# A change to a kernel

A Trainium2 kernel in raw Bass. Each change is traced through the code before it is run; then its result is given, and at the end why.

## The inputs

The reference program's inputs, by name, type and shape:

~~~text
L0_attn_x: float32 [2, 1024, 512]
L0_attn_Wq: float32 [512, 512]
L0_attn_bq: float32 [512]
L0_attn_Bq: float32 [16, 512]
L0_attn_Aq: float32 [512, 16]
L0_attn_Wk: float32 [512, 512]
L0_attn_bk: float32 [512]
L0_attn_Bk: float32 [16, 512]
L0_attn_Ak: float32 [512, 16]
L0_attn_Wv: float32 [512, 512]
L0_attn_bv: float32 [512]
L0_attn_Bv: float32 [16, 512]
L0_attn_Av: float32 [512, 16]
L0_attn_Wo: float32 [512, 512]
L0_attn_bo: float32 [512]
L0_attn_Bo: float32 [16, 512]
L0_attn_Ao: float32 [512, 16]
L0_ffn_Wg: float32 [512, 8]
L0_ffn_W1: float32 [8, 512, 704]
L0_ffn_W3: float32 [8, 512, 704]
L0_ffn_W2: float32 [8, 704, 512]
L0_ffn_sw1: float32 [512, 704]
L0_ffn_sw3: float32 [512, 704]
L0_ffn_sw2: float32 [704, 512]
~~~

## The kernel

This version passes the check below. Parts that the changes do not touch are left out, as marked.

~~~python
from contextlib import ExitStack
import concourse.bass as bass
from concourse import mybir
F32 = mybir.dt.float32
FR = mybir.dt.float32r
BF16 = mybir.dt.bfloat16
U32 = mybir.dt.uint32
ACT = mybir.ActivationFunctionType
ALU = mybir.AluOpType
AX = mybir.AxisListType
P = 128
B, L, D = 2, 1024, 512
T = B * L
NT = T // P
DC = D // P
HEADS = 16
HD = D // HEADS
HG = P // HD
NG = HEADS // HG
RANK = 16
LORA = 8.0 / RANK
SCALE = float(HD) ** -0.5
HALF = 512
# ... lines 24 to 29 stand in the diff
EPS = 1e-5
W_ORDER = (2, 1, 0, 3)
RSTACK = 80
SPLIT = ((0, 0), (0, 1), (1, 0))
class Arena:
    def __init__(self, nc, start, end):
        self.nc, self.at, self.end = nc, start, end
    def __call__(self, name, shape, dt):
        size = mybir.dt.size(dt)
        for n in shape[1:]:
            size *= n
        t = self.nc.alloc_sbuf_tensor_at(name, shape, dt, offset=self.at)
        self.at += (size + 31) // 32 * 32
        assert self.at <= self.end, (name, self.at, self.end)
        return t
class Chain:
    def __init__(self, eng, sem, base=0):
        self.eng, self.sem, self.base, self.k = eng, sem, base, 0
# ... lines 48 to 51 left out
RING = 4
# ... lines 53 to 77 left out
HALVES = 4 * NG
ZERO_HALVES = (2, 6)
SUMS = [7] * (HALVES - 3) + [6, 7, 6]
# ... lines 81 to 86 left out
V_FIRST = 11
FIRST_ORDER = "AAAAB xx WWWW B V x WW V x WW B V x WW V x WW V x B V x V V".replace(" ", "")
# ... lines 89 to 118 left out
        self.first = isinstance(g, int) and g == 0 and h == 0
# ... lines 120 to 123 left out
        before = len(PRO_USES) if self.first else n_uses(h + 3, last and h > 0)
        self.before = before
# ... lines 126 to 155 left out
def emit(nc, ctx, x, W, bias, bo, Bm, Am, Wg, W1, W3, W2, sw1, sw3, sw2, out):
    sems = {}
    def sem(name):
        if name not in sems:
            sems[name] = ctx.enter_context(nc.semaphore(name))
        return sems[name]
    bank = [ctx.enter_context(nc.psum_tensor(f"bank{i}", [P, 512], F32))[:] for i in range(8)]
    work, score_bank = bank[0:WORK], bank[WORK:WORK + SCORE]
    pj, ov, dn = bank[5:8]
# ... lines 165 to 172 stand in the diff
    v_rows = v_d.rearrange("(t p) d -> p t d", p=P)
    attn_cols = [attn_d[s].rearrange("(c p) t -> p c t", p=P) for s in range(2)]
    keep = Arena(nc, (nc.sbuf_base + 31) // 32 * 32, nc.sbuf_usable_end)
    xT = [keep(f"xT{s}", [P, DC, T], FR) for s in ("hi", "lo")]
    ident = keep("ident", [P, P], F32)
    ones32 = keep("ones32", [P, HD], F32)
    zeros = keep("zeros", [P, D // 8], F32)
    region = keep.at
    V_BYTES = KC * P * 4
    att = Arena(nc, region, nc.sbuf_usable_end)
# ... lines 183 to 185 left out
    Wsl = att("Wsl", [P, 2, 2, DC, P], FR)
    V = [att(f"V{i}", [P, KC, P], F32) for i in range(2)]
    small_at = att.at
    bcol = att("bcol", [P, 2], F32)
    mx = [att(f"mx{i}", [P, 16, 2], F32) for i in range(2)]
# ... lines 191 to 194 left out
    overlay = att.at
# ... lines 196 to 198 left out
    sum_at = att.at - RING * HG * HALF * 4
    psum = att("psum", [P, HG, HALF], F32)
    stp = Arena(nc, overlay, att.at)
    w_raw = [stp(f"w_raw{i}", [P, DC, D], F32) for i in range(2)]
# ... lines 203 to 205 left out
    w_stage = [[stp(f"w_stage{i}{s}", [P, D], FR) for s in ("hi", "lo")] for i in range(2)]
    wv = [stp(f"wv{s}", [P, DC, D], FR) for s in ("hi", "lo")]
    bv_bc = stp("bv_bc", [P, D], F32)
    v_sb = [stp(f"v_sb{i}", [P, D], F32) for i in range(2)]
    bs = stp("bs", [P, 4, D], FR)
    as_ = stp("as_", [P, 4, D], FR)
    spare = Arena(nc, small_at - V_BYTES * 2 - 2 * DC * DC * P * 2 - 4 * L * 4, small_at)
    w_stage += [[spare(f"w_stage{i}{s}", [P, D], FR) for s in ("hi", "lo")] for i in (2, 3)]
    raw = Arena(nc, region, small_at)
    lora_c = raw("lora_c", [P, 4, DC, RANK], F32)
# ... lines 216 to 236 stand in the diff
    sidx = mid("sidx", [P, NT], U32)
# ... lines 238 to 251 stand in the diff
    wgp = gate("wgp", [P, DC, P], FR)
    lgT = gate("lgT", [2 * E, T], F32)
    ffn = Arena(nc, freed, early_end)
    w2 = [ffn(f"w2{s}", [P, FC, D], FR) for s in ("hi", "lo")]
# ... lines 256 to 262 stand in the diff
            return (score_bank + work)[i % (SCORE + WORK)]
# ... lines 264 to 274 stand in the diff
        return (k % 4, k // 4) if n < 3 else (k % 2, 2 + (k - 2 * DC) // 2)
    def x1_bank(t):
        return bank[(2, 3, 5, 6, 7)[t % 5] if t < NT // 2 else (2, 3, 5)[t % 3]]
    def o_bank(t):
        return pj if t < NT // 2 else bank[(0, 1, 4)[t % 3]]
    def cols(i, j):
        return bass.ds(i * 512 + j * P, P)
    def slot_cols(k, j):
        return slice(k * CAP + j * P, k * CAP + (j + 1) * P)
    def up_cols(wd, c):
        return wd.rearrange("(c p) h -> p c h", p=P)[:, :, c * P:min((c + 1) * P, F)]
    @block.sync
# ... lines 287 to 301 stand in the diff
                    sp.wait_ge(sem("x_t"), t - 7)
                sp.dma_start(xin[t % 8][:], x_rows[t * P:(t + 1) * P, :]).then_inc(sem(f"x_ld{t % 8}"), 16)
        def store_w(n):
            for dc in range(DC):
                i, _ = staged(n, dc)
# ... lines 307 to 319 stand in the diff
        load_w(2)
        load_x(6, 8)
        store_w(1)
        def load_part(m, c):
            for s in range(2):
                sp.dma_start(f32(Wsl[:, m, s]), wt_d[m, s][:, :, bass.ds(c, P)]).then_inc(sem("qk"[m] + "_ld"), 16)
# ... lines 326 to 331 stand in the diff
            sp.dma_start(V[b][:], v_rows[:, b * KC:(b + 1) * KC, bass.ds(c, P)]).then_inc(sem(f"v_ld{b}"), 16)
        def stack(b, m, pair):
            dst, parts = ((Qs[b], (0, 1, 0)), (Ks[b], (0, 0, 1)))[m]
            for hh in (2 * pair, 2 * pair + 1):
                for r, s in enumerate(parts):
                    sp.dma_start(f32(dst[32 * r:32 * r + 32, hh, :]),
                                 f32(plane[m][s][32 * hh:32 * hh + 32, :])).then_inc(sem(f"{'qk'[m]}_stack_{pair}"), 16)
        def put_mrow(b, hf, need):
            sp.wait_ge(sem("wk_done"), need)
            for hh in range(HG):
# ... lines 342 to 346 left out
        def stack_unit(b, k_need, q_need, v=None):
# ... lines 348 to 354 left out
                    load_slot(value((group + 1) * P))
                next_mrow(v)
# ... lines 357 to 370 stand in the diff
        for i in range(2):
            sp.wait_ge(sem(f"v_st{i}"), 16 * NT // 4)
# ... lines 373 to 376 left out
        def half(v):
# ... lines 378 to 398 left out
            if not v.first:
# ... lines 400 to 404 left out
            if v.n in ZERO_HALVES:
                clear(ZERO_HALVES.index(v.n))
# ... lines 407 to 416 stand in the diff
                    sp.wait_ge(sem(f"{m}_stack_{pair}"), 2 * NG * 96)
            for i in range(2):
                sp.wait_ge(sem(f"w_st{i}"), 32 * 4)
            for s in range(2):
                sp.dma_start(f32(wo[s][:]), wt_d[3, s]).then_inc(sem("wo_ld"), 16)
# ... lines 422 to 424 left out
        def load_bo(v):
            sp.wait_ge(sem("pv_done"), v.halves(KC))
            sp.dma_start(bo_bc[:], bo.rearrange("(o d) -> o d", o=1).to_broadcast([P, D])).then_inc(sem("bo_ld"), 16)
            sp.dma_start(wg_raw[:], Wg.rearrange("(c p) e -> p c e", p=P)).then_inc(sem("wg_ld"), 16)
            sp.wait_ge(sem("st_full"), v.halves(HG * KC))
        def load_at(t):
# ... lines 431 to 434 left out
            for s in range(2):
                sp.dma_start(f32(at[t % 4][s][:]), attn_cols[s][:, :, t * P:(t + 1) * P]).then_inc(sem(f"at_ld{t % 4}"), 16)
        def load_xr(t):
            if t >= 4:
                sp.wait_ge(sem("y_done"), t - 3)
            sp.dma_start(xr[t % 4][:], x_rows[t * P:(t + 1) * P, :]).then_inc(sem(f"xr_ld{t % 4}"), 16)
        def store(v):
# ... lines 442 to 444 left out
            for s, part in enumerate((f32(attn_hi[:]), attn_sb[hf][:])):
                sp.dma_start(attn_d[s][bass.ds(r, P), b * L + hf * HALF:b * L + (hf + 1) * HALF],
                             part).then_inc(sem(f"at_st{hf}"), 16)
# ... lines 448 to 482 left out
        def load_slots(e):
            for j in range(2):
# ... lines 485 to 492 stand in the diff
        for i in range(4):
# ... lines 494 to 502 stand in the diff
            ee = value(e)
            load_set(*expert_weights(ee), e * FC + FC, in_set)
# ... lines 505 to 508 left out
        for t in range(NT):
# ... lines 510 to 513 left out
            sp.dma_start(out_rows[t * P:(t + 1) * P, :], rows(t)).then_inc(sem("out_st"), 16)
        sp.wait_ge(sem("out_st"), 16 * NT)
    @block.gpsimd
    def _(po):
        po.memset(ident[:], 0.0).then_inc(sem("blank"), 1)
        po.memset(ones32[:], 1.0).then_inc(sem("const"), 1)
        po.memset(zeros[:], 0.0).then_inc(sem("zeros"), 1)
        po.wait_ge(sem("blank"), 1)
        po.affine_select(out=ident[:], in_=ident[:], compare_op=ALU.not_equal, fill=1.0, base=0,
                         pattern=[[-1, P]], channel_multiplier=1).then_inc(sem("const"), 1)
        def store_v(t):
            po.wait_ge(sem("v_done"), t + 1)
            po.dma_start(v_d[t * P:(t + 1) * P, :], v_sb[t % 2][:]).then_inc(sem(f"v_st{t % 2}"), 16)
# ... lines 527 to 533 stand in the diff
            if w == "a":
                store_v(t)
                t += 1
        for i in range(2):
            po.wait_ge(sem(f"w_st{i}"), 32 * 4)
        po.memset(f32(Ks[1][96:97, :, :]), 1.0).then_inc(sem("ks_ones"), 1)
        po.wait_ge(sem("ks_ones"), 2)
        def sums(n):
            if n:
                po.wait_ge(sem("den_done"), n)
            for kc in range(1, SUMS[n]):
                for p in range(2):
                    pr = slice(2 * p, 2 * p + 2)
                    po.wait_ge(sem("exp_done"), n * (HG * KC) + (HG * kc + 2 * p + 2))
# ... lines 548 to 551 left out
        def residual(t):
# ... lines 553 to 555 left out
            po.tensor_tensor(xr[t % 4][:], xr[t % 4][:], bo_bc[:], ALU.add).then_inc(sem("xb_rdy"), 1)
# ... lines 557 to 571 left out
        po.affine_select(out=tri[:], in_=tri[:], compare_op=ALU.is_ge, fill=0.0, base=0,
                         pattern=[[1, P]], channel_multiplier=-1).then_inc(sem("rt_const"), 1)
# ... lines 574 to 590 stand in the diff
                po.dma_start(oe_d[bass.ds(e * CAP + i * P, P), :], oe_sb[i][:]).then_inc(sem(f"oe_st{i}"), 16)
        with po.Fori(0, E) as e:
# ... lines 593 to 596 left out
        for t in range(NT):
            po.indirect_dma_start(out=rows(t), out_offset=None, in_=oe_d,
                                  in_offset=bass.IndirectOffsetOnAxis(ap=sidx[:, t:t + 1], axis=0),
                                  bounds_check=E * CAP - 1, oob_is_err=False,
                                  compute_op=ALU.add).then_inc(sem(f"all_added{t}"), 16)
    @block.tensor
    def _(pe):
        def split3(dst, lhs, rhs):
            for dc in range(DC):
                for k, (a, b) in enumerate(SPLIT):
# ... lines 607 to 609 left out
        def turn(dst, src):
            for c in range(DC):
                mm = nc.tensor.transpose(dst[:, c * P:(c + 1) * P], src[:, c * P:(c + 1) * P], ident[:])
# ... lines 613 to 620 stand in the diff
            mm.then_inc(sem("a_t"), 1)
        def weights(n, start=0, stop=DC):
# ... lines 623 to 634 stand in the diff
                mm = nc.tensor.matmul(dst, bs[0:RSTACK, m, dc * P:(dc + 1) * P], as_[0:RSTACK, m, :],
                                      start=False, stop=True)
                mm.then_inc(sem("w_mm"), 1)
        def turn_x(start, stop):
# ... lines 639 to 657 stand in the diff
            if DC - 1 in quarters:
                mm.then_inc(sem("v_mm"), 1)
        x, k, t = 0, 0, 0
        for w in FIRST_ORDER:
# ... lines 662 to 664 left out
            elif w == "W":
# ... lines 666 to 670 left out
        def project_unit(m, ph, b, quarters, n, ld_need):
            if 0 in quarters:
                pe.wait_ge(sem("qk"[m] + "_ld"), ld_need)
# ... lines 674 to 682 left out
        def use(j, kind, slot, nm_need):
            dst = work[j % WORK]
            if kind[0] == "smax":
                _, ahead, hh, qt, part = kind
# ... lines 687 to 694 left out
        for n, (m, ph) in enumerate(PRO_PROJ[:4]):
            if n == 0:
                pe.wait_ge(sem("w_lo"), 3 * DC)
# ... lines 698 to 702 left out
        n, piece, part, dc = 0, 0, 0, 0
# ... lines 704 to 723 left out
        pe.wait_ge(sem("ks_ones"), 1)
        pe.wait_ge(sem("w_lo"), 4 * DC)
        pe.wait_ge(sem("v_done"), NT)
        def score(v, i):
            kc, hh = i // HG, i % HG
            ring = SCORE + WORK if v.n == HALVES - 1 else SCORE
            if i >= ring:
                pe.wait_ge(sem("exp_done"), v.halves(HG * KC, i - ring + 1))
            elif i >= SCORE:
                pe.wait_ge(sem("wk_done"), v.number(0))
            elif not v.first:
                held = max(k for k in range(HG * KC) if k % SCORE == i)
                pe.wait_ge(sem("exp_done"), v.halves(HG * KC, held + 1 - HG * KC))
# ... lines 737 to 739 left out
        def values(v, kc):
            pe.wait_ge(sem("exp_done"), v.halves(HG * KC, HG * (kc + 1)))
# ... lines 742 to 745 left out
                    pe.wait_ge(sem("ov_read"), v.halves(1))
# ... lines 747 to 759 left out
        def late_sum(n, kc):
            pe.wait_ge(sem("exp_done"), n * (HG * KC) + HG * (kc + 1))
# ... lines 762 to 787 left out
        late = [(n, kc) for n in range(HALVES) for kc in range(SUMS[n], KC)]
        early = list(range(HALVES))
# ... lines 790 to 792 left out
                pe.wait_ge(sem("ks_ones"), 2)
# ... lines 794 to 862 left out
        def down(c, q, sets, width):
# ... lines 864 to 867 left out
            down_tiles(c, range(width // P)).then_inc(sem("used2"), 1)
        def turn_slots(e, banks):
            for j in range(2):
                pe.wait_ge(sem(f"xd_ld{j}"), e * 16 + 16)
                turn(banks[j], xdi[j]).then_inc(sem("xd_t"), 1)
# ... lines 873 to 899 left out
        nc.tensor.matmul(bank[7][:, P:2 * P], allone[:], choices, start=True, stop=True).then_inc(sem("rt_mm"), 1)
# ... lines 901 to 923 left out
        def expert(e, k, first=False, last=False):
            q, sets = e * FC + 2 * FC, e * FC + FC
            for c in range(1, FC):
                up_slots(c, e, k)
                if c == 1:
                    if first:
                        pe.wait_ge(sem("acc_done"), 8)
                    pe.wait_ge(sem("oe_rdy"), e * 2 + 2)
# ... lines 932 to 941 left out
        expert(0, 0, first=True)
# ... lines 943 to 947 left out
        for c in range(1, FC):
            up(c, q2, again, 512, tokens(2))
            if c == 1:
                pe.wait_ge(sem("oe_rdy"), 2 * E + 2)
# ... lines 952 to 972 left out
    def _(ac):
        ACTV = nc.scalar.activation
        ac.sem_inc(sem("oe_rdy"), 2)
        def turned(i, j, src, full, done):
            ac.wait_ge(sem(full[0]), i * 4 + (j + 1 + full[1]))
            ACTV(xT[0][:, :, cols(i, j)], src.rearrange("p (c n) -> p c n", c=DC), ACT.Identity).then_inc(sem(done), 1)
        def a_factor(n):
            ac.wait_ge(sem("a_t"), n + 1)
            ACTV(as_[0:RSTACK, W_ORDER[n]].rearrange("p (n c) -> p n c", c=DC),
                 a_bank(n)[0:RSTACK, :].rearrange("p (c n) -> p n c", c=DC), ACT.Copy, scale=LORA).then_inc(sem("a_ev"), 1)
        def b_factor(n):
            m = W_ORDER[n]
            ac.wait_ge(sem("b_ld" if n else "b_ld_first"), 16 * (RSTACK // RANK) * (3 if n else 1))
            ACTV(bs[0:RSTACK, m], lora_b[0:RSTACK, m], ACT.Identity).then_inc(sem("b_hi"), 1)
        def weights(n, start=0, stop=DC):
# ... lines 988 to 993 stand in the diff
                     ACT.Identity).then_inc(sem("w_hi"), 1)
# ... lines 995 to 1000 stand in the diff
        for w in FIRST_ORDER:
            if w == "A":
                a_factor(na)
                na += 1
            elif w == "B":
                b_factor(nb)
                nb += 1
            elif w == "x":
# ... lines 1009 to 1013 left out
        def plane_hi(m, ph, n, slot_need, stack_need):
            ac.wait_ge(sem("pj_full"), n)
            ac.wait_ge(sem("qk"[m] + "_ld"), slot_need)
            if stack_need is not None:
                for pair in range(HG // 2):
                    ac.wait_ge(sem(f"{'qk'[m]}_stack_{pair}"), stack_need)
            ACTV(plane[m][0][:, ph * HALF:(ph + 1) * HALF], pj, ACT.Identity,
                 bias=bcol[:, m:m + 1]).then_inc(sem("pl_hi"), 1)
# ... lines 1022 to 1024 left out
        i, dc = 4, 0
# ... lines 1026 to 1032 left out
        for i in range(2):
            ac.wait_ge(sem(f"w_st{i}"), 32 * 4)
            ac.wait_ge(sem(f"v_st{i}"), 16 * NT // 2)
        def half(v):
            done = 0
            for kc in range(KC):
# ... lines 1039 to 1045 left out
                for hh in range(HG):
                    i = HG * kc + hh
                    ac.wait_ge(sem("st_full"), v.halves(HG * KC, i + 1))
                    ACTV(prob[kc % RING][:, hh, :], score_at(v, i), ACT.Exp, scale=SCALE).then_inc(sem("exp_done"), 1)
# ... lines 1050 to 1059 left out
        def take_ov(v):
# ... lines 1061 to 1063 left out
            ACTV(attn_sb[hf][:], ov, ACT.Copy).then_inc(sem("ov_read"), 1)
        def split_hi(v):
# ... lines 1066 to 1068 left out
            ACTV(attn_hi[:], dn, ACT.Identity).then_inc(sem("attn_hi"), 1)
        def root(k, start, stop):
            ac.wait_ge(sem("ln_var"), k)
            ACTV(ln_s[:, start:stop], ln_v[:, start:stop], ACT.Sqrt).then_inc(sem("ln_root"), 1)
        def x1(k, start, stop):
            ac.wait_ge(sem("ln_shift"), k)
            for t in range(start, stop):
                ACTV(rows(t), rows(t), ACT.Identity, scale=ln_scale[:, t:t + 1],
                     bias=ln_shift[:, t:t + 1]).then_inc(sem("x1_rdy"), 1)
# ... lines 1078 to 1084 left out
        def wgp_split():
            ac.wait_ge(sem("wgp_zero"), 1)
            ac.wait_ge(sem("wg_ld"), 16)
            ACTV(wgp[:, :, 0:E], wg_raw[:], ACT.Identity).then_inc(sem("wgp_hi"), 1)
# ... lines 1089 to 1091 left out
        def take_logits(i):
            ac.wait_ge(sem("lg_full"), i + 1)
            ACTV(lgT[:, i * 512:(i + 1) * 512], bank[6 + i % 2][0:2 * E, :], ACT.Copy).then_inc(sem("lg_ev"), 1)
        def conv(kind, c, sets, need):
            if kind == 13:
# ... lines 1097 to 1099 left out
                ACTV(w13[c][0][:], raw13[c % 2][:, 0:1 + (c < FC - 1)], ACT.Identity).then_inc(sem("conv13_hi"), 1)
            else:
# ... lines 1102 to 1104 left out
                ACTV(w2[0][:, c], raw2[c % 2][:], ACT.Identity).then_inc(sem("conv2_hi"), 1)
        def step(c, q, width, last=False):
# ... lines 1107 to 1109 left out
            ACTV(sa[r][p0:P, 0:width], bank[2 * r][0:P - p0, 0:width], ACT.Silu).then_inc(sem("sa_rdy"), 1)
            ac.wait_ge(sem("h_done"), q + (c + 3))
            if not last:
                ac.wait_ge(sem("used2"), q + (c + 1))
            ACTV((last_hid if last else hid[r][0][:])[p0:P, 0:width], sa[r][p0:P, 0:width], ACT.Identity).then_inc(sem("hid_hi"), 1)
        def steps(q, width, own, ahead, between=None, slots=None, turned_after=3):
# ... lines 1116 to 1122 stand in the diff
                    conv(kind, cc, *own)
                for kind, cc in CONV_BEFORE.get(c, ()) if ahead else ():
                    conv(kind, cc, *ahead)
# ... lines 1126 to 1131 stand in the diff
        wgp_split()
        x1_hi(3, 8)
# ... lines 1134 to 1143 left out
        step(0, 0, 512)
        take_logits(2)
# ... lines 1146 to 1169 stand in the diff
            expert(h * 2, 0)
# ... lines 1171 to 1177 stand in the diff
                     bias=ln2_shift[:, t:t + 1]).then_inc(sem("out_rdy"), 1)
        def root2(k, start, stop):
            ac.wait_ge(sem("ln_var"), k)
            ACTV(ln2_s[:, start:stop], ln2_v[:, start:stop], ACT.Sqrt).then_inc(sem("ln_root"), 1)
# ... lines 1182 to 1192 left out
    def _(ve):
# ... lines 1194 to 1199 left out
        def turned(i, j, src, hi, lo):
            ve.wait_ge(sem(hi), i * 4 + (j + 1))
            TT(xT[1][:, :, cols(i, j)], src.rearrange("p (c n) -> p c n", c=DC), f32(xT[0][:, :, cols(i, j)]),
# ... lines 1203 to 1211 stand in the diff
            low = as_[64:64 + RANK, m].rearrange("p (n c) -> p n c", c=DC)
            nc.vector.scalar_tensor_tensor(out=low, in0=a_bank(n)[64:64 + RANK, :].rearrange("p (c n) -> p n c", c=DC),
                                           scalar=LORA, in1=f32(low), op0=ALU.mult,
                                           op1=ALU.subtract).then_inc(sem("a_lo"), 1)
        def b_factor(n):
            m = W_ORDER[n]
            ve.wait_ge(sem("b_hi"), n + 1)
            TT(bs[32:32 + RANK, m], lora_b[32:32 + RANK, m], f32(bs[32:32 + RANK, m]),
               ALU.subtract).then_inc(sem("b_lo"), 1)
        def weights(n, start=0, stop=DC):
            for dc in range(start, stop):
# ... lines 1223 to 1228 stand in the diff
        def turned_x(start, stop):
            for t in range(start, stop):
                turned(t // 4, t % 4, bank[t % 4], "x_hi", "x_lo")
        def make_v(t):
# ... lines 1233 to 1235 left out
            TT(v_sb[t % 2][:], bank[6 + t % 2], bv_bc[:], ALU.add).then_inc(sem("v_done"), 1)
        x, k, t, na, nb = 0, 0, 0, 0, 0
        for w in FIRST_ORDER:
# ... lines 1239 to 1255 left out
        def plane_lo(m, ph, n):
            part = slice(ph * HALF, (ph + 1) * HALF)
# ... lines 1258 to 1261 left out
        def use(kind, j, n, hf, stack_need):
            src = work[j % WORK]
            ve.wait_ge(sem("wk_full"), n)
            if kind[0] == "smax":
                _, ahead, hh, qt, part = kind
# ... lines 1267 to 1272 left out
            if kind == LAST_SMAX:
                ve.wait_ge(sem("wk_done"), n)
                RED(nm[:], mx[1 - hf][:], AX.X, ALU.max, negate=True).then_inc(sem("nm_rdy"), 1)
# ... lines 1276 to 1280 left out
        n, i, t, dc = 0, 4, V_FIRST, 0
# ... lines 1282 to 1315 left out
        def invert(v, start, stop):
            if start == 0:
                ve.wait_ge(sem("den_done"), v.halves(1))
            for q in range(start, stop):
                part = dn[:, q * P:(q + 1) * P]
                nc.vector.reciprocal(part, part).then_inc(sem("rden"), 1)
# ... lines 1322 to 1324 left out
            ve.wait_ge(sem("ov_read"), v.halves(1))
            TT(dn, attn_sb[hf][:], dn, ALU.mult).then_inc(sem("norm_done"), 1)
        def split_lo(v):
            ve.wait_ge(sem("attn_hi"), v.n)
            TT(attn_sb[1 - v.hf][:].bitcast(FR), dn, f32(attn_hi[:]), ALU.subtract).then_inc(sem("at_done"), 1)
        link = attention_norm = Chain(ve, sem("ln_chain"))
        def tile(t):
# ... lines 1332 to 1339 left out
            TT(rows(t), o_bank(t), xr[t % 4][:], ALU.add).then_inc(sem("y_done"), 1)
# ... lines 1341 to 1350 left out
        def scales(k, start, stop):
            r, tt, v, scale = (x[:, start:stop] for x in (ln_r, ln_t, ln_v, ln_scale))
# ... lines 1353 to 1383 left out
        def step(c, q, width, last=False):
# ... lines 1385 to 1387 left out
            TT(sa[r][p0:P, 0:width], gated[p0:P, 0:width], sa[r][p0:P, 0:width], ALU.mult).then_inc(sem("h_done"), 1)
            ve.wait_ge(sem("hid_hi"), q + (c + 1))
            high = last_hid if last else hid[r][0][:]
            rest = hid[r][1][:, 0:width] if c < FC - 1 else high[0:FTAIL, 0:width]
# ... lines 1392 to 1422 left out
        link = Chain(ve, sem("rt_chain"))
# ... lines 1424 to 1429 left out
        link(RED(r2["mx"][:], r3["lg"][:], AX.X, ALU.max))
        TT(r3["d"][:], r3["lg"][:], over_e(r2["mx"]), ALU.subtract).then_inc(sem("rt_d"), 1)
        ve.wait_ge(sem("rt_d"), 1)
        ve.wait_ge(sem("iota"), 1)
        link(nc.vector.scalar_tensor_tensor(out=r3["c"][:], in0=r3["d"][:], scalar=0.0, in1=r3["io"][:],
                                            op0=ALU.is_equal, op1=ALU.mult))
        link(RED(r2["em"][:], r3["c"][:], AX.X, ALU.min))
        link(TT(r3["oh"][:], r3["io"][:], over_e(r2["em"]), ALU.is_equal))
# ... lines 1438 to 1444 stand in the diff
        a, b = "s0", "s1"
        for k in (1, 2, 4, 8):
            nc.vector.tensor_copy(r3[b][:, 0:k, :], r3[a][:, 0:k, :])
            link(TT(r3[b][:, k:NT, :], r3[a][:, k:NT, :], r3[a][:, 0:NT - k, :], ALU.add))
            a, b = b, a
        TT(r3["c"][:], by_t(bank[7]), r3[a][:], ALU.add).then_inc(sem("pos_rdy"), 1)
        ve.wait_ge(sem("pos_rdy"), 1)
        link(TT(r3["c"][:], r3["c"][:], r3["oh"][:], ALU.mult))
        link(RED(r2["ps"][:], r3["c"][:], AX.X, ALU.add))
        link(TS(r2["keep"][:], r2["ps"][:], float(CAP), None, ALU.is_le))
        link(nc.vector.scalar_tensor_tensor(out=r2["flat"][:], in0=r2["em"][:], scalar=float(CAP), in1=r2["ps"][:],
                                            op0=ALU.mult, op1=ALU.add))
        link(TS(r2["t"][:], r2["keep"][:], -2.0 * E * CAP, 3.0 * E * CAP - 1.0, ALU.mult, ALU.add))
        link(TT(r2["t"][:], r2["t"][:], r2["flat"][:], ALU.add))
        nc.vector.tensor_copy(sidx[:], r2["t"][:]).then_inc(sem("routed"), 1)
        def slots_lo(e, k, banks):
            for j in range(2):
                ve.wait_ge(sem("xd_hi"), e * 2 + (j + 1))
                part = slot_cols(k, j)
                TT(xT[1][:, :, part], banks[j].rearrange("p (c n) -> p c n", c=DC), f32(xT[0][:, :, part]),
                   ALU.subtract).then_inc(sem("xd_lo"), 1)
        def steps(q, width, own, ahead, slots=None, turned_after=3):
            for c in range(FC):
                step(c, q, width)
                if c == turned_after and slots is not None:
                    slots_lo(*slots)
                for kind, cc in CONV_OWN.get(c, ()) if own is not None else ():
                    conv(kind, cc, own)
                for kind, cc in CONV_BEFORE.get(c, ()) if ahead is not None else ():
                    conv(kind, cc, ahead)
        def add_shared(i, q):
            ve.wait_ge(sem("used2"), q + (FC + 2))
            ve.wait_ge(sem(f"scat{i}"), 16 * 4)
            for j in range(4):
# ... lines 1479 to 1481 left out
                TT(rows(t), bank[4 + j], rows(t), ALU.add).then_inc(sem("acc_done"), 1)
# ... lines 1483 to 1488 left out
        steps(FC, 512, None, 1, slots=(0, 0, bank[0:2]), turned_after=FC - 1)
# ... lines 1490 to 1499 left out
        link = Chain(ve, sem("ln_chain"), attention_norm.k)
# ... lines 1501 to 1511 left out
        def scales2(k, start, stop):
            r, tt, v, scale = (x[:, start:stop] for x in (ln2_r, ln2_t, ln2_v, ln2_scale))
# ... lines 1514 to 1529 left out
        for t in range(12, NT):
# ... lines 1531 to 1533 left out
            TT(rows(t), bank[t - 8], rows(t), ALU.add).then_inc(sem("acc_done"), 1)
# ... lines 1535 to 1550 left out
def kernel(**inputs):
# ... lines 1552 to 1557 left out
    for name in _INS:
        a = _np.ascontiguousarray(inputs[name])
        arrays[f"in_{name}_dram"] = a
        args.append(nc.dram_tensor(f"in_{name}_dram", a.shape, _mybir.dt.from_np(a.dtype), kind="ExternalInput").ap())
    for i, (shape, dtype) in enumerate(_OUTS):
        dt = _mybir.dt.from_np(_np.dtype(dtype))
        args.append(nc.dram_tensor(f"out_{i}_dram", shape, dt, kind="ExternalOutput").ap())
# ... lines 1565 to 1567 left out
~~~

## The check

Each version is built for the chip and then run in the instruction-level simulator with its race detector on. The run must end, and the outputs must be finite and agree with the reference within bounds. A version can fail by a data race, a semaphore race, a deadlock, NaN or inf, wrong values, a read of memory that it has not written, or a refusal by the build. The simulator fills memory that was never written with NaN and refuses most reads of bytes that still belong to an earlier tile.

## Change 1, to the kernel above

~~~diff
--- before.py
+++ after.py
@@ -24,6 +24,7 @@
 KC = L // P
 E = 8
 CAP = T // E
+ROW = D + 2
 F = 704
 FC = 6
 FTAIL = F - 5 * P
@@ -165,8 +166,7 @@
     wt_d = nc.dram_tensor("wt_d", [4, 2, P, DC, D], F32).ap()
     v_d = nc.dram_tensor("v_d", [T, D], F32).ap()
     attn_d = nc.dram_tensor("attn_d", [2, D, T], F32).ap()
-    xd_d = nc.dram_tensor("xd_d", [E * CAP, D], F32).ap()
-    gate_d = nc.dram_tensor("gate_d", [E * CAP, 1], F32).ap()
+    xd_d = nc.dram_tensor("xd_d", [E * CAP, ROW], F32).ap()
     oe_d = nc.dram_tensor("oe_d", [E * CAP, D], F32).ap()
     x_rows = x.rearrange("b l d -> (b l) d")
     out_rows = out.rearrange("b l d -> (b l) d")
@@ -216,21 +216,25 @@
     lora_a = raw("lora_a", [P, 4, DC, 3, 2 * RANK], F32)
     lora_b = raw("lora_b", [P, 4, D], F32)
     early = Arena(nc, region, small_at - V_BYTES)
-    rows_a = early("rows_a", [P, NT // 2, D], F32)
+    rows_a = early("rows_a", [P, NT // 2, ROW], F32)
     freed = early.at
-    at = [[early(f"at{i}{s}", [P, DC, P], FR) for s in ("hi", "lo")] for i in range(4)]
-    wo = [early(f"wo{s}", [P, DC, D], FR) for s in ("hi", "lo")]
-    xr = [early(f"xr{i}", [P, D], F32) for i in range(4)]
-    early_end = early.at
-    bo_bc = early("bo_bc", [P, D], F32)
+    at = [[early(f"at{i}hi", [P, DC, P], FR)] for i in range(4)]
+    for i in range(3):
+        at[i].append(early(f"at{i}lo", [P, DC, P], FR))
     wg_raw = early("wg_raw", [P, DC, E], F32)
     st6 = early("st6", [P, NT, 6], F32)
     mv = early("mv", [P, NT, 2], F32)
     ln_v, ln_s, ln_r, ln_t, ln_scale, ln_shift = (early(f"ln_{n}", [P, NT], F32) for n in ("v", "s", "r", "t", "scale", "shift"))
+    early.at = region + 2 * HG * L * 4
+    wo = [early(f"wo{s}", [P, DC, D], FR) for s in ("hi", "lo")]
+    xr = [early(f"xr{i}", [P, D], F32) for i in range(4)]
+    at[3].append(early("at3lo", [P, DC, P], FR))
+    early_end = early.at
+    bo_bc = early("bo_bc", [P, D], F32)
     mid = Arena(nc, small_at - V_BYTES, overlay)
     raw2 = [mid(f"raw2_{i}", [P, D], F32) for i in range(2)]
     r3 = {n: mid(f"r3_{n}", [P, NT, E], F32) for n in ("lg", "d", "ex", "c", "oh", "s0", "s1", "io")}
-    r2 = {n: mid(f"r2_{n}", [P, NT], F32) for n in ("mx", "sm", "gate", "em", "ps", "keep", "flat", "t")}
+    r2 = {n: mid(f"r2_{n}", [P, NT], F32) for n in ("mx", "sm", "em", "ps", "keep", "flat", "t")}
     tri = mid("tri", [P, P], BF16)
     allone = mid("allone", [P, P], BF16)
     oh_bf = mid("oh_bf", [P, NT, E], BF16)
@@ -238,14 +242,15 @@
     st2 = mid("st2", [P, NT, 6], F32)
     mv2 = mid("mv2", [P, NT, 2], F32)
     ln2_v, ln2_s, ln2_r, ln2_t, ln2_scale, ln2_shift = (mid(f"ln2_{n}", [P, NT], F32) for n in ("v", "s", "r", "t", "scale", "shift"))
-    gate_sb = mid("gate_sb", [P, E * CAP // P], F32)
-    wide = Arena(nc, overlay, sum_at)
-    rows_b = wide("rows_b", [P, NT // 2, D], F32)
+    gate_sb = mid("gate_sb", [P, 4], F32)
+    wide = Arena(nc, overlay, sum_at + 4 * NT // 2 * (ROW - D))
+    rows_b = wide("rows_b", [P, NT // 2, ROW], F32)
     w13 = [[wide(f"w13_{c}{s}", [P, 2, DC, P], FR) for s in ("hi", "lo")] for c in range(2)]
-    late = Arena(nc, sum_at, nc.sbuf_usable_end)
+    late = Arena(nc, wide.at, nc.sbuf_usable_end)
     raw13 = [late(f"raw13_{i}", [P, 2, DC, P], F32) for i in range(2)]
     w13 += [[late(f"w13_{c}{s}", [P, 2, DC, P], FR) for s in ("hi", "lo")] for c in (2, 3)]
-    xdi = [late(f"xdi{i}", [P, D], F32) for i in range(2)]
+    xdi_pair = late("xdi", [P, 2, ROW], F32)
+    xdi = [xdi_pair[:, i] for i in range(2)]
     late_at = late.at
     w13 += [[late(f"w13_{c}{s}", [P, 2 if c < FC - 1 else 1, DC, P], FR) for s in ("hi", "lo")] for c in (4, 5)]
     gate = Arena(nc, late_at, late.at)
@@ -256,7 +261,7 @@
     sa = [ffn(f"sa{i}", [P, 512], F32) for i in range(2)]
     hid = [[ffn(f"hid{i}{s}", [P, 512], FR) for s in ("hi", "lo")] for i in range(2)]
     oe_sb = [ffn(f"oe_sb{i}", [P, D], F32) for i in range(2)]
-    last_hid = xdi[0][:].bitcast(FR)
+    last_hid = xdi[0][:, 0:D].bitcast(FR)
     block = ctx.enter_context(nc.Block())
     def score_at(v, i):
         if v.n == HALVES - 1:
@@ -264,11 +269,15 @@
         return score_bank[i % SCORE]
     def f32(ap):
         return ap.bitcast(F32)
+    def rows_gate(t):
+        return (rows_a if t < NT // 2 else rows_b)[:, t % (NT // 2)]
     def rows(t):
-        return (rows_a if t < NT // 2 else rows_b)[:, t % (NT // 2)]
+        return rows_gate(t)[:, 0:D]
     def a_bank(n):
         return bank[(7, 6, 3, 2)[n]]
     def w_bank(k):
+        if k < DC:
+            return bank[(4, 5, 3, 2)[k]]
         return bank[(4 if k < 3 * DC else WORK) + k % 2]
     def staged(n, dc):
         k = (n - 1) * DC + dc
@@ -287,15 +296,18 @@
     def _(sp):
         def value(e):
             return e if isinstance(e, int) else sp.snap(e)
-        for m in range(4):
-            sp.dma_start(lora_c[:, m], Am[m].rearrange("(p c) r -> p c r", c=DC)).then_inc(sem("lora_ld"), 16)
         def load_b(m):
             for r in range(0, RSTACK, RANK):
-                sp.dma_start(lora_b[r:r + RANK, m], Bm[m]).then_inc(sem("b_ld_first" if m == W_ORDER[0] else "b_ld"), 16)
+                sp.dma_start(lora_b[r:r + RANK, m], Bm[m]).then_inc(sem("b_ld"), 16)
         def load_w(n):
             if n >= 2:
                 sp.wait_ge(sem("w_mm"), DC * (n - 1))
-            sp.dma_start(w_raw[n % 2][:], W[W_ORDER[n]].rearrange("(c p) d -> p c d", p=P)).then_inc(sem(f"w_ld{n % 2}"), 16)
+            rows_w = W[W_ORDER[n]].rearrange("(c p) d -> p c d", p=P)
+            if n:
+                sp.dma_start(w_raw[n % 2][:], rows_w).then_inc(sem(f"w_ld{n % 2}"), 16)
+            else:
+                sp.dma_start(w_raw[0][:, :, 0:D // 2], rows_w[:, :, 0:D // 2]).then_inc(sem("w_ld_half"), 16)
+                sp.dma_start(w_raw[0][:, :, D // 2:D], rows_w[:, :, D // 2:D]).then_inc(sem("w_ld0"), 16)
         def load_x(start, stop):
             for t in range(start, stop):
                 if t >= 8:
@@ -307,13 +319,15 @@
                 sp.wait_ge(sem("w_lo"), n * DC + dc + 1)
                 for s in range(2):
                     sp.dma_start(wt_d[W_ORDER[n], s][:, dc, :], f32(w_stage[i][s][:])).then_inc(sem(f"w_st{i}"), 16)
-        load_b(W_ORDER[0])
         load_x(0, 1)
         load_w(0)
         load_x(1, 2)
         load_w(1)
         for m in W_ORDER[1:]:
             load_b(m)
+        for m in (1, 0):
+            sp.dma_start(bcol[:, m:m + 1],
+                         bias[m][0:P].rearrange("(p o) -> p o", o=1)).then_inc(sem("qk"[m] + "_ld"), 16)
         load_x(2, 4)
         sp.dma_start(bv_bc[:], bias[2].rearrange("(o d) -> o d", o=1).to_broadcast([P, D])).then_inc(sem("bv_ld"), 16)
         load_x(4, 6)
@@ -326,6 +340,8 @@
             sp.dma_start(bcol[:, m:m + 1],
                          bias[m][bass.ds(c, P)].rearrange("(p o) -> p o", o=1)).then_inc(sem("qk"[m] + "_ld"), 16)
         def load_slot(c):
+            for i in range(4):
+                sp.wait_ge(sem(f"w_st{i}"), 32 * 2)
             for m in (1, 0):
                 load_part(m, c)
         def load_v(b, c):
@@ -357,14 +373,8 @@
             stack(b, 1, 1)
             stack(b, 0, 1)
         load_x(8, 10)
-        for i in range(4):
-            sp.wait_ge(sem(f"w_st{i}"), 32)
-        load_part(1, 0)
         store_w(2)
         load_x(10, 12)
-        for i in range(4):
-            sp.wait_ge(sem(f"w_st{i}"), 32 * 2)
-        load_part(0, 0)
         load_x(12, 16)
         load_w(3)
         stack_unit(0, 2, 4)
@@ -407,10 +417,15 @@
         def clear(i):
             if i == 0:
                 sp.wait_ge(sem("zeros"), 1)
-                sp.dma_start(gate_d.rearrange("(p n) o -> p (n o)", p=P), zeros[:, 0:E * CAP // P]).then_inc(sem("gate_zero"), 16)
-            n = E * CAP // P // len(ZERO_HALVES)
-            sp.dma_start(xd_d.rearrange("(p n) (a b) -> p (n a) b", p=P, a=8)[:, i * n * 8:(i + 1) * n * 8, :],
-                         zeros[:].unsqueeze(1).to_broadcast([P, n * 8, D // 8])).then_inc(sem("xd_zero"), 16)
+            width = D // 8
+            total = E * CAP // P * ROW // width
+            n = total // len(ZERO_HALVES)
+            flat = xd_d.rearrange("(p n) d -> p (n d)", p=P)
+            sp.dma_start(flat[:, i * n * width:(i + 1) * n * width].rearrange("p (a b) -> p a b", b=width),
+                         zeros[:].unsqueeze(1).to_broadcast([P, n, width])).then_inc(sem("xd_zero"), 16)
+            if i == 0:
+                rest = flat[:, n * len(ZERO_HALVES) * width:]
+                sp.dma_start(rest, zeros[:, 0:rest.shape[1]]).then_inc(sem("xd_zero"), 16)
         def load_wo():
             for m in "qk":
                 for pair in range(HG // 2):
@@ -485,8 +500,8 @@
                 r = value(e * CAP + j * P)
                 if not (isinstance(e, int) and e == 0):
                     turned = value(e * 2 + (j - 1))
-                    sp.wait_ge(sem("xd_t"), turned)
-                sp.dma_start(xdi[j][:], xd_d[bass.ds(r, P), :]).then_inc(sem(f"xd_ld{j}"), 16)
+                    sp.wait_ge(sem("xd_hi"), turned)
+                sp.dma_start(xdi[j], xd_d[bass.ds(r, P), :]).then_inc(sem(f"xd_ld{j}"), 16)
         def expert_weights(e):
             return [w[bass.ds(e, 1)].rearrange("o a b -> (o a) b") for w in (W1, W3, W2)]
         load_set(W1[0], W3[0], W2[0], FC, in_set[:3])
@@ -494,9 +509,6 @@
             sp.wait_ge(sem(f"scat{i}"), 16 * 4)
         load_slots(0)
         load_set(W1[0], W3[0], W2[0], FC, in_set[3:])
-        sp.wait_ge(sem("gate_put"), 16 * NT)
-        sp.dma_start(gate_sb[:], gate_d.rearrange("(n p) o -> p (n o)", p=P),
-                     allow_slow_non_contiguous=True).then_inc(sem("gate_ld"), 16)
         load_slots(1)
         load_set(W1[0], W3[0], W2[0], FC, own)
         with sp.Fori(1, E - 1) as e:
@@ -527,7 +539,23 @@
         po.memset(lora_a[:], 0.0).then_inc(sem("as_zero"), 1)
         po.wait_ge(sem("as_zero"), 1)
         po.memset(f32(Ks[0][96:97, :, :]), 1.0).then_inc(sem("ks_ones"), 1)
-        for t in range(V_FIRST):
+        def slices(n, dc):
+            i, _ = staged(n, dc)
+            m = W_ORDER[n]
+            po.wait_ge(sem("w_lo"), n * DC + dc + 1)
+            for s in range(2):
+                po.tensor_copy(Wsl[:, m, s, dc], f32(w_stage[i][s][:, 0:P])).then_inc(sem("qk"[m] + "_ld"), 4)
+        po.wait_ge(sem("ks_ones"), 1)
+        t, k = 0, 0
+        for w in FIRST_ORDER:
+            if w == "V":
+                store_v(t)
+                t += 1
+            elif w == "W":
+                if k >= DC:
+                    slices(k // DC, k % DC)
+                k += 1
+        for t in range(t, V_FIRST):
             store_v(t)
         t = V_FIRST
         for w in "".join(PRO_ORDER.split()):
@@ -574,17 +602,12 @@
         po.wait_ge(sem("y_done"), NT)
         po.memset(f32(w2[1][0:FTAIL, FC - 1]), 0.0).then_inc(sem("w2_zero"), 1)
         po.wait_ge(sem("w2_zero"), 1)
-        po.wait_ge(sem("xd_zero"), 16 * len(ZERO_HALVES))
+        po.wait_ge(sem("xd_zero"), 16 * (len(ZERO_HALVES) + 1))
         po.wait_ge(sem("routed"), 1)
         for t in range(NT):
             po.indirect_dma_start(out=xd_d, out_offset=bass.IndirectOffsetOnAxis(ap=sidx[:, t:t + 1], axis=0),
-                                  in_=rows(t), in_offset=None, bounds_check=E * CAP - 1,
+                                  in_=rows_gate(t), in_offset=None, bounds_check=E * CAP - 1,
                                   oob_is_err=False).then_inc(sem(f"scat{t // 4}"), 16)
-        po.wait_ge(sem("gate_zero"), 16)
-        for t in range(NT):
-            po.indirect_dma_start(out=gate_d, out_offset=bass.IndirectOffsetOnAxis(ap=sidx[:, t:t + 1], axis=0),
-                                  in_=r2["gate"][:, t:t + 1], in_offset=None, bounds_check=E * CAP - 1,
-                                  oob_is_err=False).then_inc(sem("gate_put"), 16)
         def store_oe(e):
             for i in range(2):
                 po.wait_ge(sem("oe_rdy"), e * 2 + (i + 3))
@@ -613,8 +636,8 @@
             return mm
         pe.sem_inc(sem("used2"), 2)
         pe.wait_ge(sem("const"), 2)
-        pe.wait_ge(sem("a_wide"), 1)
         for n in range(4):
+            pe.wait_ge(sem("a_wide"), n + 1)
             for c in range(DC):
                 mm = nc.tensor.transpose(a_bank(n)[0:RSTACK, c * P:(c + 1) * P],
                                          lora_a[:, W_ORDER[n], c].rearrange("p g r -> p (g r)")[:, 0:RSTACK], ident[:])
@@ -623,12 +646,17 @@
             m = W_ORDER[n]
             pe.wait_ge(sem("a_lo"), n + 1)
             pe.wait_ge(sem("b_lo"), n + 1)
-            pe.wait_ge(sem(f"w_ld{n % 2}"), 16 * (n // 2 + 1))
+            if n == 0 and start < DC // 2:
+                pe.wait_ge(sem("w_ld_half"), 16)
+            else:
+                pe.wait_ge(sem(f"w_ld{n % 2}"), 16 * (n // 2 + 1))
             for dc in range(start, stop):
                 k = n * DC + dc
                 dst = w_bank(k)
-                if k >= 2:
+                if k >= DC:
                     pe.wait_ge(sem("w_lo"), k - 1)
+                elif k >= 2:
+                    pe.wait_ge(sem("a_lo"), 4)
                 for oc in range(DC):
                     nc.tensor.matmul(dst[:, oc * P:(oc + 1) * P], w_raw[n % 2][:, oc, dc * P:(dc + 1) * P],
                                      ident[:], start=oc == 0, stop=False, is_transpose=True)
@@ -639,19 +667,20 @@
             for t in range(start, stop):
                 pe.wait_ge(sem(f"x_ld{t % 8}"), t // 8 * 16 + 16)
                 if t in (2, 3):
-                    pe.wait_ge(sem("a_lo"), 4)
+                    pe.wait_ge(sem("w_lo"), DC)
                 if t >= 4:
                     pe.wait_ge(sem("x_lo"), t - 3)
                 turn(bank[t % 4], xin[t % 8]).then_inc(sem("x_t"), 1)
         def make_v(t, quarters=range(DC)):
             if 0 in quarters:
-                pe.wait_ge(sem("w_lo"), DC)
                 pe.wait_ge(sem("x_lo"), t + 1)
                 if t == 0:
                     pe.wait_ge(sem("a_lo"), 2)
                 if t >= 2:
                     pe.wait_ge(sem("v_done"), t - 1)
             for dc in quarters:
+                if t == 0:
+                    pe.wait_ge(sem("w_lo"), dc + 1)
                 for k, (a, p) in enumerate(SPLIT):
                     mm = nc.tensor.matmul(bank[6 + t % 2], xT[a][:, dc, t * P:(t + 1) * P], wv[p][:, dc, :],
                                           start=dc == 0 and k == 0, stop=dc == DC - 1 and k == 2)
@@ -988,6 +1017,8 @@
             for dc in range(start, stop):
                 i, before = staged(n, dc)
                 ac.wait_ge(sem("w_mm"), n * DC + dc + 1)
+                if n >= 2 and dc == 0:
+                    ac.wait_ge(sem("qk"[W_ORDER[n - 1]] + "_ld"), 48)
                 if n and before:
                     ac.wait_ge(sem(f"w_st{i}"), 32 * before)
                 ACTV(w_stage[i][0][:] if n else wv[0][:, dc, :], w_bank(n * DC + dc),
@@ -995,6 +1026,10 @@
         def turned_x(start, stop):
             for t in range(start, stop):
                 turned(t // 4, t % 4, bank[t % 4], ("x_t", 0), "x_hi")
+        for m in W_ORDER:
+            ac.dma_start(lora_c[:, m], Am[m].rearrange("(p c) r -> p c r", c=DC)).then_inc(sem("lora_ld"), 16)
+        for r in range(0, RSTACK, RANK):
+            ac.dma_start(lora_b[r:r + RANK, W_ORDER[0]], Bm[W_ORDER[0]]).then_inc(sem("b_ld_first"), 16)
         ac.wait_ge(sem("zeros"), 1)
         ACTV(nm[:, 0:1], zeros[:, 0:1], ACT.Copy)
         x, k, na, nb = 0, 0, 0, 0
@@ -1116,7 +1151,7 @@
             for c in range(FC):
                 step(c, q, width)
                 if c == 0 and between is not None:
-                    take_oe(between)
+                    take_oe(*between)
                 if c == turned_after and slots is not None:
                     slots_hi(*slots)
                 for kind, cc in CONV_OWN.get(c, ()) if own else ():
@@ -1126,6 +1161,7 @@
         def slots_hi(e, k, banks):
             for j in range(2):
                 ac.wait_ge(sem("xd_t"), e * 2 + (j + 1))
+                ACTV(gate_sb[:, 2 * k + j:2 * k + j + 1], xdi[j][:, D:D + 1], ACT.Copy)
                 ACTV(xT[0][:, :, slot_cols(k, j)], banks[j].rearrange("p (c n) -> p c n", c=DC),
                      ACT.Identity).then_inc(sem("xd_hi"), 1)
         x1_hi(0, 3)
@@ -1146,24 +1182,23 @@
         take_logits(3)
         ac.wait_ge(sem("rt_d"), 1)
         ACTV(r3["ex"][:], r3["d"][:], ACT.Exp).then_inc(sem("rt_ex"), 1)
-        ac.wait_ge(sem("xd_zero"), 16 * len(ZERO_HALVES))
+        ac.wait_ge(sem("xd_zero"), 16 * (len(ZERO_HALVES) + 1))
         for c in range(FC):
             if c:
                 step(c, 0, 512)
             for kind, cc in FIRST.get(c, ()):
                 conv(kind, cc, 0, None)
-        def take_oe(after):
+        def take_oe(after, k):
             ac.wait_ge(sem("used2"), after * FC + (2 * FC + 2))
             for i in range(2):
                 if not (isinstance(after, int) and after == 1):
                     ac.wait_ge(sem(f"oe_st{i}"), after * 16 - 16)
                 ACTV(oe_sb[i][:], bank[4 + i], ACT.Copy,
-                     scale=gate_sb[:, bass.ds(after * 2 - 2 + i, 1)]).then_inc(sem("oe_rdy"), 1)
+                     scale=gate_sb[:, 2 * k + i:2 * k + i + 1]).then_inc(sem("oe_rdy"), 1)
         def expert(e, k, first=False, last=False):
-            steps(e * FC + 2 * FC, CAP, (e + 1, e * FC + FC), (e + 2, e * FC + 2 * FC), between=None if first else e,
+            steps(e * FC + 2 * FC, CAP, (e + 1, e * FC + FC), (e + 2, e * FC + 2 * FC), between=None if first else (e, 1 - k),
                   slots=None if last else (e + 1, 1 - k, bank[6:8]))
         steps(FC, 512, None, (1, FC), turned_after=FC - 1, slots=(0, 0, bank[0:2]))
-        ac.wait_ge(sem("gate_ld"), 16)
         expert(0, 0, first=True)
         expert(1, 1)
         with ac.Fori(1, E // 2 - 1) as h:
@@ -1171,7 +1206,7 @@
             expert(h * 2 + 1, 1)
         expert(E - 2, 0)
         expert(E - 1, 1, last=True)
-        steps((E + 2) * FC, 512, (E + 1, (E + 1) * FC), None, between=E)
+        steps((E + 2) * FC, 512, (E + 1, (E + 1) * FC), None, between=(E, 1))
         def normalised(start, stop):
             for t in range(start, stop):
                 ACTV(rows(t), rows(t), ACT.Identity, scale=ln2_scale[:, t:t + 1],
@@ -1203,9 +1238,9 @@
                ALU.subtract).then_inc(sem(lo), 1)
         ve.wait_ge(sem("as_zero"), 1)
         ve.wait_ge(sem("lora_ld"), 16 * 4)
-        nc.vector.tensor_copy(lora_a[:, :, :, :, 0:RANK].rearrange("p m c g r -> p (m c) g r"),
-                              lora_c[:].rearrange("p m c r -> p (m c) r").unsqueeze(2).to_broadcast([P, 4 * DC, 3, RANK])
-                              ).then_inc(sem("a_wide"), 1)
+        for m in W_ORDER:
+            nc.vector.tensor_copy(lora_a[:, m, :, :, 0:RANK],
+                                  lora_c[:, m].unsqueeze(2).to_broadcast([P, DC, 3, RANK])).then_inc(sem("a_wide"), 1)
         def a_factor(n):
             m = W_ORDER[n]
             ve.wait_ge(sem("a_ev"), n + 1)
@@ -1223,6 +1258,8 @@
                 i, before = staged(n, dc)
                 hi, lo = (w_stage[i][s][:] if n else wv[s][:, dc, :] for s in range(2))
                 ve.wait_ge(sem("w_hi"), n * DC + dc + 1)
+                if n >= 2 and dc == 0:
+                    ve.wait_ge(sem("qk"[W_ORDER[n - 1]] + "_ld"), 48)
                 if n and before:
                     ve.wait_ge(sem(f"w_st{i}"), 32 * before)
                 TT(lo, w_bank(n * DC + dc), f32(hi), ALU.subtract).then_inc(sem("w_lo"), 1)
@@ -1438,7 +1475,9 @@
         nc.vector.tensor_copy(oh_bf[:], r3["oh"][:]).then_inc(sem("oh_rdy"), 1)
         ve.wait_ge(sem("rt_ex"), 1)
         link(RED(r2["sm"][:], r3["ex"][:], AX.X, ALU.add))
-        link(nc.vector.reciprocal(r2["gate"][:], r2["sm"][:]))
+        for i, part in enumerate((rows_a, rows_b)):
+            total = r2["sm"][:, i * (NT // 2):(i + 1) * (NT // 2)].unsqueeze(2).to_broadcast([P, NT // 2, ROW - D])
+            link(nc.vector.reciprocal(part[:, :, D:ROW], total))
         ve.wait_ge(sem("rt_mm"), 2)
         link(nc.vector.memset(r3["s0"][:, 0:1, :], 0.0))
         link(nc.vector.tensor_copy(r3["s0"][:, 1:NT, :], by_t(bank[7], 1)[:, 0:NT - 1, :]))
~~~

### Trace

1. Hunks in order.
 - ROW = 514. `gate_d` is gone and `xd_d` becomes [2048, 514].
 - `rows_a`, `rows_b`, `xdi` widen. `at`, `wg_raw`, `ln_*`, `wo` and `xr` move. `wide` gains 64 bytes, and `late` starts at `wide.at`.
 - `rows_gate`; `w_bank(k<4)` gives banks 4, 5, 3, 2.
 - SP: A and first B loads leave for ACT, `w_raw[0]` comes in two halves, early `bcol` loads. `load_slot` gains `w_st` waits. `load_part(1,0)`, `load_part(0,0)` and their `w_st0..3` waits are removed.
 - `clear` has three DMAs. `load_slots` waits on `xd_hi`. The gate load is gone.
 - GpSimd: `slices` copies `w_stage` into `Wsl`. Gate scatters are gone.
 - PE: waits `a_wide`, `w_ld_half`, `a_lo`, `w_lo`.
 - ACT and VE: `k_ld`/`q_ld` waits, gate copies, `take_oe(after,k)`, `a_wide` in four, reciprocal into the rows.

2. Does `clear` cover `xd_d`? Each partition has 16*514 = 8224 floats. width = 64, total = 128, n = 64, so the halves write columns 0..4095 and 4096..8191, and the rest is 32 columns. The increments are 3*16 = 48, and both waiters ask for 16*(2+1) = 48. It closes.

3. Are the gates written before the scatter? `part[:, :, D:ROW]` is [128,8,2] for each of `rows_a` and `rows_b`, linked on VE before `routed`. GpSimd waits for `routed`, then reads `rows_gate(t)`. Later users take `rows(t)`, the 512-column slice. It closes.

4. Gate slots. `slots_hi(0,0)` writes columns 0,1 and expert(0,0) then writes 2,3 for expert 1. Expert(1,1) first calls `take_oe(1,0)`, reading 0,1, and only at c=3 rewrites 0,1 for expert 2. Expert(7,1) reads slot 0 for expert 6, and the last `steps` reads slot 1 for expert 7. The gate copy precedes the `xd_hi` increment on ACT. `take_oe` waits on `used2`, downstream of `xd_lo` and `xd_hi`. Reloading `xdi[j]` for e=1, j=0 waits `xd_hi` >= 1, after the copy. No fault.

5. Banks in the first phase. k=2 and k=3 use banks 3 and 2, which held A factors 2 and 3, and PE waits `a_lo` >= 4. Tiles t=2,3 then take banks 2,3 after `w_lo` >= 4. k=4 takes bank 4 after `w_lo` >= 3, which covers k=0. `make_v(0)` waits `w_lo` >= dc+1 for each `wv` quarter. ACT and VE follow the same letters, so no cycle shows.

6. Split load. dc=0,1 read columns 0..255 and wait `w_ld_half`; dc=2,3 wait `w_ld0` >= 16. n=2 waits for 32, which is one second-half load plus `load_w(2)`. `b_ld_first` gets 5*16 = 80 and `b_ld` 240, as waited for.

7. `slices`. FIRST_ORDER has 12 W letters, so k=4..11 gives n=1 (m=1) and n=2 (m=0). Eight copies of 4 plus 16 from `bcol` make 48, the first need. The 8 V letters leave stores 8..10 to the following loop. Can `w_stage` be overwritten before the copy? n=2, dc=0 waits `k_ld` >= 48 and n=3 waits `q_ld` >= 48, on both ACT and VE. That closes for the GpSimd reader.

8. What else did the removed block order? It waited for `w_st0..3` >= 64 before `load_part(0, 0)`, so `q_ld` could reach 48 only after every n=2 store had finished reading `w_stage`. Which bytes are those? Slots 2 and 3 come from `spare`, starting at `small_at - V_BYTES * 2 - 2 * DC * DC * P * 2 - 4 * L * 4`. V is 2*4096, `Wsl` is 8192, and 4*L*4 = 16384 is four 4096-byte planes. So `spare` starts at the planes, directly below `Wsl`. Slots 2 and 3 take 4*2048 = 8192 bytes, the first two planes. `plane[0]`, the q planes, fits those bytes, and the old waits agree: k needed only 32, q needed 64. The plane declaration itself is left out.

9. Does another line now order the q plane write after those stores? SP issues `sp.dma_start(wt_d[W_ORDER[n], s][:, dc, :], f32(w_stage[i][s][:]))` for n=2, dc=2,3, once `w_lo` reaches 11 and 12. GpSimd copies the same slots after the same counts and brings `q_ld` to 48 without any `w_st` wait. PE's q projection waits for `q_ld`. `plane_hi` waits `pj_full` and `q_ld`, and `stack_need` appears only when not None; then ACT writes `plane[0][0]`. On a first q write none of these implies `w_st2` or `w_st3` >= 64. ACT's staging wait for n=3 covers slots 0 and 1 only, and later `w_st` waits use `range(2)`.

10. Could the SP queue close it? The stores are issued before `load_x(10, 12)`, so a loaded x tile may prove issue. The Trainium skill's DMA page says completion is not FIFO per issuing engine and only the full semaphore count shows a finished DMA. The new wait in `load_slot` stands on SP, before slot loads of later groups that follow the first planes, and orders nothing for ACT's first q plane. The DMA read of `w_stage[2]`/`w_stage[3]` and the plane write remain unordered.

11. Shared semaphore. `k_ld` and `q_ld` now mix DMA 16s with GpSimd 4s. Can a later group's load meet the new 48 waits early? Such loads follow planes made after PE saw 48, so no earlier count is borrowed. Whether the builder objects to the mix is not shown.

12. Overlay shifts. `rows_b` is 16448 bytes and `w13` 0..1 take 16384, so `wide` ends at sum_at+64. `raw13_1` now ends at sum_at+8256, 64 bytes into the second `prob` buffer if that ring starts at `sum_at`; the loading waits are left out. `late` adds 8192+16384+4128+12288 and ends 96 bytes past the old end; the limit cannot be formed from the printed lines. Front of `early`: 16448+14336+1024 = 31808, below 32768. `wg_raw` now lies there, under `pv_done`; the half that calls `load_bo` is not shown.

13. Weighing: gates, clearing, banks and slot counts hold. The removed `w_st2`/`w_st3` waits were the visible protection between n=2 staging stores and q planes over the same bytes. A detector comparing orderings should report it in the prologue, ahead of anything uncertain in step 12. Values may well be right in time, but the forecast is a data race in SBUF.

Verdict before the run: it fails with a data race (chance of passing: 30 in 100).

### Result

The version passed the check. It also gave the right result on a Trainium2 chip.

## Why change 1 passed

A near version failed with a data race:

~~~text
RaceCondition: Single-core race (core 0)
WRITE(xr3_120) without proper synchronization with prior op READ(V0_61) which is PE instruction #2156, but this WRITE is only synchronized with PE instructions through #2134. The current op is SDMA packets on HWDGE queue of SP (qSPDynamicHW) engines 0,1,2,3,4,5,6,7,8,9,10,11,12,13,14,15 (#369 on engine 0).
Prior Instruction I-5328 :  PE Matmult wait:S[ov_read]>=13 out=[dt.float32@bank6_set:[[512, 32], [1, 512]]] in=[dt.float32@prob0_73_set:[[2048, 128], [1, 512]], dt.float32@V0_61_set:[[1024, 128], [1, 32]]] start_tensor_calc=True stop_tensor_calc=False tile_size=(128, 32) tile_position=(0, 0) 
[cut]
~~~

From that version to this one:

~~~diff
--- before.py
+++ after.py
@@ -219,13 +219,17 @@
     rows_a = early("rows_a", [P, NT // 2, ROW], F32)
     freed = early.at
-    at = [[early(f"at{i}{s}", [P, DC, P], FR) for s in ("hi", "lo")] for i in range(4)]
-    wo = [early(f"wo{s}", [P, DC, D], FR) for s in ("hi", "lo")]
-    xr = [early(f"xr{i}", [P, D], F32) for i in range(4)]
-    early_end = early.at
-    bo_bc = early("bo_bc", [P, D], F32)
+    at = [[early(f"at{i}hi", [P, DC, P], FR)] for i in range(4)]
+    for i in range(3):
+        at[i].append(early(f"at{i}lo", [P, DC, P], FR))
     wg_raw = early("wg_raw", [P, DC, E], F32)
     st6 = early("st6", [P, NT, 6], F32)
     mv = early("mv", [P, NT, 2], F32)
     ln_v, ln_s, ln_r, ln_t, ln_scale, ln_shift = (early(f"ln_{n}", [P, NT], F32) for n in ("v", "s", "r", "t", "scale", "shift"))
+    early.at = region + 2 * HG * L * 4
+    wo = [early(f"wo{s}", [P, DC, D], FR) for s in ("hi", "lo")]
+    xr = [early(f"xr{i}", [P, D], F32) for i in range(4)]
+    at[3].append(early("at3lo", [P, DC, P], FR))
+    early_end = early.at
+    bo_bc = early("bo_bc", [P, D], F32)
     mid = Arena(nc, small_at - V_BYTES, overlay)
     raw2 = [mid(f"raw2_{i}", [P, D], F32) for i in range(2)]
~~~

Widening `rows_a` by 64 bytes could most easily have broken the overlay after it. In the near version, `rows_a` takes 16448 bytes, `at` 16384, `wo` 16384 and `xr` 8192, so `xr3` ends at `region` + 57408. The printed sizes suggest planes at `region` + 32768, `Wsl` at 49152 and `V0` at 57344; their start is inferred, because declarations are left out. The message fits: the write of `xr3_120` meets a PE read of `V0_61`, PE #2156, while its ordering reaches only #2134.

`early.at = region + 2 * HG * L * 4` resets the arena to 32768. `wo` lies exactly on the planes, whose stack waits stand in `load_wo`, and `xr` fills 49152 to 57344, ending where `V0` begins. The moved `at3lo` takes 57344 to 59392 and `bo_bc` ends at 61440, the arena limit. These share `V0`; `load_bo` waits `sem("pv_done"), v.halves(KC)`. The order for `at3lo` is likely through that wait, as part of `load_at` is left out.

The deciding rule comes from code and message: `load_xr` has no wait of its own for t < 4, so its bytes must not reach `V0`.

The trace in hindsight. Steps 8 to 10 led to the wrong forecast. Step 10 said the stores' reads and the plane write "remain unordered", and step 13 called the removed waits "the visible protection". The clean run rejects that as a checker fault. Step 8 also misread the removed waits when it said that "the old waits agree" with a q plane hazard: `load_part(1, 0)` and `load_part(0, 0)` read `wt_d`, which the n=1 and n=2 stores fill, so counts of 32 and 64 are what those DRAM reads needed, and `slices` no longer reads `wt_d`. Step 10 cited only completion that is not FIFO. The DMA page also says that on one queue of one engine a completed later descriptor means an earlier one has finished reading, and this hazard is a write after a read. A later x load on the same engines could therefore close it; which printed wait does so is not pinned, and the plane order was inferred.

Step 12 summed only the front of `early`: "31808, below 32768". It never placed `wo`, `xr`, `at3lo` and `bo_bc` against planes, `Wsl` and `V0`. The reset constant, the sizes in `spare` and the unguarded `load_xr` for t < 4 would have shown that 64 bytes was the risk and that the reset removes it. Its 96-byte growth of `late` is counted correctly.

To carry over. When a buffer in a hand-placed overlay grows, recompute the start and end of every later buffer against the older tiles beneath, since its load may wait only for the tile it used to cover. Before calling a removed DMA wait a race, separate unfinished reads from unfinished writes and look for a later completion on the same queue and engines.
